# Moving the next image's value projections, their DRAM store and the per-image scale computation to later steps of the turn

A Trainium2 kernel in raw Bass, reviewed for correctness before it was run.

## The reference

~~~python
import numpy as np
import jax
import jax.numpy as jnp
def _softmax(x, axis=-1):
    return jax.nn.softmax(x, axis=axis)
def _gelu(x):
    return jax.nn.gelu(x, approximate=True)
def _silu(x):
    return jax.nn.silu(x)
def _sigmoid(x):
    return jax.nn.sigmoid(x)
def _layernorm(x, axis=-1, eps=1e-5):
    m = jnp.mean(x, axis=axis, keepdims=True)
    v = jnp.var(x, axis=axis, keepdims=True)
    return (x - m) / jnp.sqrt(v + eps)
def _scatter_add(tgt, idx, src, axis=0):
    return tgt.at[idx].add(src)
def _segment_sum(src, seg, n):
    return jax.ops.segment_sum(src, seg, n)
kernel_name = 'mk_conv_seq_d2_conv_nchw256_842cee'
def setup_inputs(seed: int = 0):
    np.random.seed(seed)
    _w = jnp.asarray
    def _rec_inputs():
        import jax
        import jax.numpy as jnp
        _gk = jax.random.key(seed)
        x = -0.0002928 + 1 * jax.random.normal(jax.random.fold_in(_gk, 1), (4, 256, 64, 64), jnp.float32)
        return x
    x = _rec_inputs()
    def _L0_conv_setup():
        import jax, jax.numpy as jnp
        import numpy as np
        B, C, H, W = (4, 256, 64, 64)
        CQK = C // 8
        key = jax.random.key(seed)
        ks = jax.random.split(key, 5)
        x = jax.random.normal(ks[0], (B, C, H, W), dtype=jnp.float32)
        Wq = jax.random.normal(ks[1], (CQK, C), dtype=jnp.float32) * (1.0 / np.sqrt(C))
        Wk = jax.random.normal(ks[2], (CQK, C), dtype=jnp.float32) * (1.0 / np.sqrt(C))
        Wv = jax.random.normal(ks[3], (C, C), dtype=jnp.float32) * (1.0 / np.sqrt(C))
        Wo = jax.random.normal(ks[4], (C, C), dtype=jnp.float32) * (1.0 / np.sqrt(C))
        gamma = jnp.ones((1,), dtype=jnp.float32)
        return {'x': x, 'Wq': Wq, 'Wk': Wk, 'Wv': Wv, 'Wo': Wo, 'gamma': gamma}
    _L0_conv_all = _L0_conv_setup()
    _L0_conv_in = {k: v for k, v in _L0_conv_all.items() if k in ('Wq', 'Wk', 'Wv', 'Wo', 'gamma', )}
    del _L0_conv_all
    def _L1_conv_setup():
        import jax, jax.numpy as jnp
        import numpy as np
        EPS = 1e-05
        def _bn(x, gamma, beta, mean, var):
            scale = gamma * jax.lax.rsqrt(var + EPS)
            return (x - mean[:, None, None]) * scale[:, None, None] + beta[:, None, None]
        def _prelu(x, alpha):
            a = alpha[0]
            return jnp.where(x >= 0, x, a * x)
        def _up2_nearest(x):
            return jnp.repeat(jnp.repeat(x, 2, axis=2), 2, axis=3)
        key = jax.random.key(seed)
        ks = jax.random.split(key, 12)
        B, C, H, W = (8, 256, 192, 192)
        x = jax.random.normal(ks[0], (B, C, H, W), dtype=jnp.float32)
        mag_w = jax.random.normal(ks[1], (C, C), dtype=jnp.float32) * (1.0 / np.sqrt(C))
        mag_b = jax.random.normal(ks[2], (C,), dtype=jnp.float32) * 0.01
        phase_w = jax.random.normal(ks[3], (2 * C, 2 * C), dtype=jnp.float32) * (1.0 / np.sqrt(2 * C))
        phase_b = jax.random.normal(ks[4], (2 * C,), dtype=jnp.float32) * 0.01
        mag_gamma = jnp.ones((C,), jnp.float32)
        mag_beta = jnp.zeros((C,), jnp.float32)
        mag_mean = jax.random.normal(ks[5], (C,), dtype=jnp.float32) * 0.1
        mag_var = jax.random.uniform(ks[6], (C,), jnp.float32, 0.5, 1.5)
        phase_gamma = jnp.ones((2 * C,), jnp.float32)
        phase_beta = jnp.zeros((2 * C,), jnp.float32)
        phase_mean = jax.random.normal(ks[7], (2 * C,), dtype=jnp.float32) * 0.1
        phase_var = jax.random.uniform(ks[8], (2 * C,), jnp.float32, 0.5, 1.5)
        alpha = jnp.full((1,), 0.25, jnp.float32)
        return {'x': x, 'mag_w': mag_w, 'mag_b': mag_b, 'phase_w': phase_w, 'phase_b': phase_b, 'mag_gamma': mag_gamma, 'mag_beta': mag_beta, 'mag_mean': mag_mean, 'mag_var': mag_var, 'phase_gamma': phase_gamma, 'phase_beta': phase_beta, 'phase_mean': phase_mean, 'phase_var': phase_var, 'alpha': alpha}
    _L1_conv_all = _L1_conv_setup()
    _L1_conv_in = {k: v for k, v in _L1_conv_all.items() if k in ('mag_w', 'mag_b', 'phase_w', 'phase_b', 'mag_gamma', 'mag_beta', 'mag_mean', 'mag_var', 'phase_gamma', 'phase_beta', 'phase_mean', 'phase_var', 'alpha', )}
    del _L1_conv_all
    return {
        "x": x,
        "L0_conv_Wq": _L0_conv_in["Wq"],
        "L0_conv_Wk": _L0_conv_in["Wk"],
        "L0_conv_Wv": _L0_conv_in["Wv"],
        "L0_conv_Wo": _L0_conv_in["Wo"],
        "L0_conv_gamma": _L0_conv_in["gamma"],
        "L1_conv_mag_w": _L1_conv_in["mag_w"],
        "L1_conv_mag_b": _L1_conv_in["mag_b"],
        "L1_conv_phase_w": _L1_conv_in["phase_w"],
        "L1_conv_phase_b": _L1_conv_in["phase_b"],
        "L1_conv_mag_gamma": _L1_conv_in["mag_gamma"],
        "L1_conv_mag_beta": _L1_conv_in["mag_beta"],
        "L1_conv_mag_mean": _L1_conv_in["mag_mean"],
        "L1_conv_mag_var": _L1_conv_in["mag_var"],
        "L1_conv_phase_gamma": _L1_conv_in["phase_gamma"],
        "L1_conv_phase_beta": _L1_conv_in["phase_beta"],
        "L1_conv_phase_mean": _L1_conv_in["phase_mean"],
        "L1_conv_phase_var": _L1_conv_in["phase_var"],
        "L1_conv_alpha": _L1_conv_in["alpha"],
    }
def reference(x, L0_conv_Wq, L0_conv_Wk, L0_conv_Wv, L0_conv_Wo, L0_conv_gamma, L1_conv_mag_w, L1_conv_mag_b, L1_conv_phase_w, L1_conv_phase_b, L1_conv_mag_gamma, L1_conv_mag_beta, L1_conv_mag_mean, L1_conv_mag_var, L1_conv_phase_gamma, L1_conv_phase_beta, L1_conv_phase_mean, L1_conv_phase_var, L1_conv_alpha):
    import jax
    import jax.numpy as jnp
    def _L0_conv_ref(x, Wq, Wk, Wv, Wo, gamma):
        import jax, jax.numpy as jnp
        import numpy as np
        B, C, H, W = (4, 256, 64, 64)
        CQK = C // 8
        b, c, h, w = x.shape
        n = h * w
        xf = x.reshape(b, c, n)
        q = jnp.einsum('qc,bcn->bqn', Wq, xf)
        k = jnp.einsum('qc,bcn->bqn', Wk, xf)
        v = jnp.einsum('vc,bcn->bvn', Wv, xf)
        scale = 1.0 / jnp.sqrt(jnp.asarray(q.shape[1], dtype=x.dtype))
        attn = jnp.einsum('bqn,bqm->bnm', q, k) * scale
        attn = jax.nn.softmax(attn, axis=-1)
        out = jnp.einsum('bvm,bnm->bvn', v, attn)
        out = out.reshape(b, c, h, w)
        out = jnp.einsum('oc,bchw->bohw', Wo, out)
        return gamma[0] * out + x
    def _L1_conv_ref(x, mag_w, mag_b, phase_w, phase_b, mag_gamma, mag_beta, mag_mean, mag_var, phase_gamma, phase_beta, phase_mean, phase_var, alpha):
        import jax, jax.numpy as jnp
        import numpy as np
        EPS = 1e-05
        def _bn(x, gamma, beta, mean, var):
            scale = gamma * jax.lax.rsqrt(var + EPS)
            return (x - mean[:, None, None]) * scale[:, None, None] + beta[:, None, None]
        def _prelu(x, alpha):
            a = alpha[0]
            return jnp.where(x >= 0, x, a * x)
        def _up2_nearest(x):
            return jnp.repeat(jnp.repeat(x, 2, axis=2), 2, axis=3)
        B, C, H, W = x.shape
        ph, pw = (H // 8, W // 8)
        nP = ph * pw
        p = x.reshape(B, C, ph, 8, pw, 8).transpose(0, 2, 4, 1, 3, 5).reshape(B * nP, C, 8, 8)
        low = p.reshape(B * nP, C, 4, 2, 4, 2).mean(axis=(3, 5))
        high = p - _up2_nearest(low)
        low = jnp.einsum('oc,nchw->nohw', mag_w, low) + mag_b[:, None, None]
        low = _prelu(_bn(low, mag_gamma, mag_beta, mag_mean, mag_var), alpha)
        hs = jnp.concatenate([high, jnp.roll(high, 1, axis=2)], axis=1)
        hs = jnp.einsum('oc,nchw->nohw', phase_w, hs) + phase_b[:, None, None]
        hs = _prelu(_bn(hs, phase_gamma, phase_beta, phase_mean, phase_var), alpha)
        high = hs[:, :C]
        out = _up2_nearest(low) + high
        out = out.reshape(B, ph, pw, C, 8, 8).transpose(0, 3, 1, 4, 2, 5).reshape(B, C, H, W)
        return out
    def _gn(v, G=32, eps=1e-5):
        B_, C_, H_, W_ = v.shape
        g = v.reshape(B_, G, C_ // G, H_, W_)
        m = jnp.mean(g, axis=(2, 3, 4), keepdims=True)
        s = jnp.var(g, axis=(2, 3, 4), keepdims=True)
        return ((g - m) / jnp.sqrt(s + eps)).reshape(v.shape)
    def _ln_c(v, eps=1e-6):
        m = jnp.mean(v, axis=1, keepdims=True)
        s = jnp.var(v, axis=1, keepdims=True)
        return (v - m) / jnp.sqrt(s + eps)
    def _ln_t(v, eps=1e-5):
        m = jnp.mean(v, axis=-1, keepdims=True)
        s = jnp.var(v, axis=-1, keepdims=True)
        return (v - m) / jnp.sqrt(s + eps)
    def _to_tokens(v):
        B_, C_, H_, W_ = v.shape
        return v.reshape(B_, C_, H_ * W_).transpose(0, 2, 1)
    def _from_tokens(t, like):
        B_, C_, H_, W_ = like.shape
        return t.transpose(0, 2, 1).reshape(B_, C_, H_, W_)
    x = _L0_conv_ref(x, L0_conv_Wq, L0_conv_Wk, L0_conv_Wv, L0_conv_Wo, L0_conv_gamma)
    x = _L1_conv_ref(x, L1_conv_mag_w, L1_conv_mag_b, L1_conv_phase_w, L1_conv_phase_b, L1_conv_mag_gamma, L1_conv_mag_beta, L1_conv_mag_mean, L1_conv_mag_var, L1_conv_phase_gamma, L1_conv_phase_beta, L1_conv_phase_mean, L1_conv_phase_var, L1_conv_alpha)
    return x
_drawn_inputs = setup_inputs
def setup_inputs(seed=0):
    import zlib
    import numpy as np
    out = dict(_drawn_inputs(seed))
    spreads = {'L1_conv_mag_gamma': (1.0, 0.2),
     'L1_conv_mag_beta': (0.0, 0.1),
     'L1_conv_phase_gamma': (1.0, 0.2),
     'L1_conv_phase_beta': (0.0, 0.1)}
    factors = {'L1_conv_mag_b': 6.008, 'L1_conv_phase_b': 6.689}
    for name, (base, spread) in spreads.items():
        noise = np.random.default_rng([zlib.crc32(name.encode()), seed]).standard_normal(out[name].shape)
        drawn = base * np.exp(spread * noise) if base else spread * noise
        out[name] = jnp.asarray(drawn.astype(out[name].dtype))
    for name, factor in factors.items():
        out[name] = (out[name] * factor).astype(out[name].dtype)
    return out
~~~

## The kernel before

This version passed the check below.

Parts that the change does not touch are left out, as marked.

~~~python
import concourse.bass as bass
from concourse import mybir
from contextlib import ExitStack
B, C, HW = 4, 256, 64 * 64
DQK = 32
CT = C // 128
CH = 512
NCH = HW // CH
MT = HW // 128
SUB = CH // 128
ALL = B * NCH
ROWS, WID = CH // 64, 64
LOWN = CH // 4
SCALE = DQK ** -0.5
EPS = 1e-5
SHIFT = 9.0
EVEN_FIRST = NCH // 2 + 1
UW = C + 1
LEAD = 2
ROUND_X, ROUND_CONV, SCAN, NEGATIVE, QUERIES = 9, 14, 20, 26, 27
DOUBLE = (11, 13, 15, 16, 18, 25)
ND, NK = MT // 2, MT // 2
TURNED = range(NCH // 2, NCH)
RING = 4
RISE = 6
UNITS = [("d", i) for i in range(RISE)]
for i in range(ND - RISE):
    UNITS += [("k", i), ("d", RISE + i)]
UNITS += [("k", k) for k in range(ND - RISE, NK)]
AT = {unit: t for t, unit in enumerate(UNITS)}
EXP_AT = [AT["k", k] - 5 for k in range(NK)]
LOW_AT = [AT["k", k] - (3 if k < ND - RISE else 4) for k in range(NK)]
MAXIMA = [(j, m) for j in range(SUB) for m in range(NCH) if m not in TURNED] + [(j, m) for m in TURNED for j in range(SUB)]
def slot_of(j, m):
    return (m - TURNED[0]) * SUB + j
class Plan:
    def __init__(self, steps, before=None):
        self.numbered, self.number = {}, {}
        for t, tasks in sorted(steps.items()):
# ... lines 40 to 42 left out
        assert len(self.number) % 2 == 0
        kind, turns = before or (None, 0)
        self.first = kind.first + turns if kind else 0
        self.start = kind.start + kind.uses * turns if kind else 0
def steps_with_maxima(steps, negmax_after=1):
    left = list(MAXIMA)
    t = 3
    while left:
        for _ in range(2 if t in DOUBLE else 1):
            j, m = left.pop(0)
            assert m not in TURNED or t > LOW_AT[slot_of(j, m)]
            steps.setdefault(t, []).append(("max", j, m))
        t += 1
    steps[t - 1 + negmax_after] = [("negmax",)]
    return steps
FULL = Plan(steps_with_maxima({0: [("kq",), ("u", 0)], 2: [("u", 1)], 5: [("y", 0)], 6: [("y", 1)], 20: [("low", 0)],
                               21: [("low", 1)], 22: [("high", 0)], 24: [("high", 1)]}, negmax_after=2))
LAST = Plan(steps_with_maxima({4: [("y", 0)], 5: [("y", 1)], 20: [("low", 0, 1)], 22: [("high", 0)], 24: [("high", 1)]}),
            before=(FULL, ALL - NCH))
FINAL = Plan({4: [("y", 0)], 5: [("y", 1)], 19: [("low", 0)], 20: [("low", 1)], 21: [("high", 0)], 23: [("high", 1)]},
             before=(LAST, NCH - 1))
TAIL = Plan({0: [("y", 0), ("y", 1), ("low", 0), ("low", 1), ("high", 0), ("high", 1)]}, before=(FINAL, 1))
MAXIMA_BY_KEYS = [(j, m) for m in range(NCH) for j in range(SUB)]
FIRST = [("wu", 0), ("wu", 1)] + [("max",) + jm for jm in MAXIMA_BY_KEYS] + [("negmax",)]
def attention_conv(nc, x, wqk, wv, wo, phase_w, mag_w, params, gamma, alpha, out, q_dram):
    f32, f32r, f16 = mybir.dt.float32, mybir.dt.float32r, mybir.dt.float16
    ALU, ACT, AX = mybir.AluOpType, mybir.ActivationFunctionType, mybir.AxisListType
    ds = bass.ds
    x_v = x.rearrange("b (t p) (k n) -> b k p t n", p=128, n=CH)
    out_v = out.rearrange("b (t p) (k n) -> b k p t n", p=128, n=CH)
    ctx = ExitStack()
    with ctx:
        def sb(name, shape, dt=f32):
            return ctx.enter_context(nc.sbuf_tensor(name, shape, dt))
        def sem(name):
            return ctx.enter_context(nc.semaphore(name))
# ... lines 79 to 85 left out
        uh_dram = nc.dram_tensor("uh_scratch", (NCH, 128, SUB * UW), f16, kind="Internal").ap()
        ul_dram = nc.dram_tensor("ul_scratch", (NCH, 128, SUB * C), f16, kind="Internal").ap()
# ... lines 88 to 145 left out
        O = [ctx.enter_context(nc.psum_tensor(f"O{i}", [128, 512], f32)) for i in range(SUB)]
        S = [ctx.enter_context(nc.psum_tensor(f"S{i}", [128, 512], f32)) for i in range(2)]
        M = [ctx.enter_context(nc.psum_tensor(f"M{i}", [128, 512], f32)) for i in range(2)]
        PK = [[O[0], O[1], O[2]], [O[3], S[0], S[1]]]
# ... lines 150 to 166 left out
        s_filled, probs_ready, lo_ready = sem("s_filled"), sem("probs_ready"), sem("lo_ready")
        slot_probs, slot_low, turn_seen = sem("slot_probs"), sem("slot_low"), sem("turn_seen")
        turned = [sem(f"turned{i}") for i in range(RING)]
        d_weighed, k_weighed, nmax_done, bias_ready = sem("d_weighed"), sem("k_weighed"), sem("nmax_done"), sem("bias_ready")
        pe_started = sem("pe_started")
        u_stored = sem("u_stored")
        u_direct_loaded, u_turned_loaded = sem("u_direct_loaded"), sem("u_turned_loaded")
        o02_out, o13_out, rs_step, on_ready = sem("o02_out"), sem("o13_out"), sem("rs_step"), sem("on_ready")
# ... lines 175 to 179 left out
        FB = (len(FIRST) + 1) // 2, len(FIRST) // 2
        def use(plan, g, n):
            return plan.uses * g + (FB[n % 2] + plan.start - plan.uses * plan.first + n // 2)
        def emptied(eng, plan, g, *tasks):
            for task in tasks:
                n = plan.number[task]
                eng.wait_ge(m_free[n % 2], use(plan, g, n) + 1)
        def kind_of(plan, kind):
            return [task for task in plan.number if task[0] == kind]
        def turns(eng, turn, before_image=None, before_last=None, image_end=None):
            inner = NCH - 1 if image_end else NCH
            with eng.Fori(0, B // 2 - 1) as pair_i:
                for parity in range(2):
                    if before_image:
                        before_image(pair_i * 2 + parity, parity)
                    with eng.Fori(0, inner) as c:
                        turn(pair_i * (2 * NCH) + parity * NCH + c, parity, c, FULL, scans=True)
                    if image_end:
                        image_end(pair_i * (2 * NCH) + parity * NCH + inner, parity, inner, scans=True)
            if before_image:
                before_image(B - 2, 0)
            with eng.Fori(0, inner) as c:
                turn((B - 2) * NCH + c, 0, c, FULL, scans=False)
            if image_end:
                image_end((B - 2) * NCH + inner, 0, inner, scans=False)
            if before_last:
                before_last()
            with eng.Fori(0, NCH - 1) as c:
                turn((B - 1) * NCH + c, 1, c, LAST, scans=False)
            turn(ALL - 1, 1, NCH - 1, FINAL, scans=False)
        HR = ROWS // 2
        def rows(buf, t, r):
            return buf[:, t, :, :].rearrange("p (h two) (w s) -> p two h w s", two=2, s=2)[:, r]
        def spread(buf, t):
            return buf[:, t, :].rearrange("p (h w a) -> p h w a", h=HR, a=1).to_broadcast([128, HR, WID // 2, 2])
        def split_frequencies(eng, ops, plan, g):
            emptied(eng, plan, g, ("y", 1))
            for t in range(CT):
                yp = y[:, t, :, :].rearrange("p r (w s) -> p s r w", s=2)
                ins = ops.tensor_tensor(pair[:, t, :, :], yp[:, 0], yp[:, 1], ALU.add)
            ins.then_inc(pairs_ready, 1)
            eng.wait_ge(pairs_ready, g + 1)
            pp = pair[:, :, :, :].rearrange("p t (h s) w -> p s (t h) w", s=2)
            ops.tensor_tensor(low4[:, :, :, :].rearrange("p t h w -> p (t h) w"), pp[:, 0], pp[:, 1],
                                    ALU.add).then_inc(low4_ready, 1)
            eng.wait_ge(low4_ready, g + 1)
            ops.tensor_tensor(low[:, :, :].rearrange("p t n -> p (t n)"),
                                    low4[:, :, :, :].rearrange("p t h w -> p (t h w)"),
                                    quarter[:, 0:1].to_broadcast([128, CT * LOWN]), ALU.mult).then_inc(low_ready, 1)
            eng.wait_ge(low_ready, g + 1)
            for t in range(CT):
                for r in range(2):
                    ins = ops.tensor_tensor(rows(high, t, r), rows(y, t, r), spread(low, t), ALU.subtract)
            ins.then_inc(high_ready, 1)
        def low_conv_in(eng, ops, g):
            eng.wait_ge(hh_ready, g + 1)
            for t in range(CT):
                for r in (0, HR):
                    ops.tensor_tensor(hl[:, t, 1 + r:1 + r + HR, :], high[:, t, r:r + HR, :],
                                            hh[:, t, 1 + r:1 + r + HR, :].bitcast(f32), ALU.subtract)
            ops.tensor_tensor(hl[:, :, 0, :], high[:, :, ROWS - 1, :], hh[:, :, 0, :].bitcast(f32), ALU.subtract)
            ops.tensor_tensor(ll[:, :, :], low[:, :, :], lh[:, :, :].bitcast(f32), ALU.subtract).then_inc(conv_in, 1)
        block = ctx.enter_context(nc.Block())
        @block.sync
        def _(sp):
# ... lines 245 to 277 left out
            sp.dma_start(xr[:, :, :], x_v[B - 1, NCH - 1]).then_inc(xr_loaded, 16)
            def turn_slot(g, k):
                sp.wait_ge(slot_low, NK * g + k + 1)
                sp.wait_ge(k_weighed, NK * g + k + 1)
# ... lines 282 to 284 left out
            def load_u(m, filled):
                sp.dma_start(uh_flat[:, m * SUB * UW:(m + 1) * SUB * UW], uh_dram[m]).then_inc(filled, 16)
                sp.dma_start(ul_flat[:, m * SUB * C:(m + 1) * SUB * C], ul_dram[m]).then_inc(filled, 16)
            def load_direct_u(g, m):
                sp.wait_ge(d_weighed, ND * g + SUB * (m + 1))
                load_u(m, u_direct_loaded)
# ... lines 291 to 293 left out
            def turn(g, parity, c, plan, scans, ends_image=False):
                slot = c if isinstance(c, int) else ds(c, 1)
                flat = (lambda dram: dram[slot]) if isinstance(c, int) else (lambda dram: dram[slot].rearrange("k q n -> (k q) n"))
                if plan is FULL:
                    sp.wait_ge(x_split[0], EVEN_FIRST + g)
                    gk = (g + 1 + NCH) % ALL
                    sp.dma_start(xb[:, :, :], x_v[ds(gk // NCH, 1), ds(gk % NCH, 1)]).then_inc(xb_loaded, 16)
                    sp.wait_ge(qsave_ready, NCH + g + 1)
                    sp.dma_start(flat(q_dram), qsave[96:128, :]).then_inc(qsave_free, 16)
                turn_slot(g, 0)
                if plan is not FINAL:
                    sp.wait_ge(qst_ready, g + 2)
                    if plan is FULL:
                        sp.wait_ge(qsave_free, 16 * (NCH + g + 2))
                    fetch_q((c + 2) % NCH if isinstance(c, int) else ds((c + 2) % NCH, 1))
                turn_slot(g, 1)
                if plan is FULL:
                    emptied(sp, plan, g, ("u", 1))
                    sp.dma_start(flat(uh_dram), uh_next_flat[:, :]).then_inc(u_stored, 16)
                    sp.dma_start(flat(ul_dram), ul_next_flat[:, :]).then_inc(u_stored, 16)
                sp.wait_ge(out_ready, g + 1)
                gp = (g + (ALL - 2)) % ALL
                sp.dma_start(out_v[ds(gp // NCH, 1), ds(gp % NCH, 1)], z[:, :, :]).then_inc(out_stored, 16)
                turn_slot(g, 2)
                if ends_image:
                    sp.wait_ge(u_stored, 32 * g + 64)
                    sp.sem_inc(turn_seen, 1)
                    load_direct_u(g, 0)
                turn_slot(g, 3)
                emptied(sp, plan, g, ("y", 1))
                if scans:
                    gs = (g + 2 * NCH) % ALL
                    sp.dma_start(xr[:, :, :], x_v[ds(gs // NCH, 1), ds(gs % NCH, 1)]).then_inc(xs_loaded, 16)
                else:
                    sp.dma_start(xr[:, :, :], x_v[ds(g // NCH, 1), ds(g % NCH, 1)]).then_inc(xr_loaded, 16)
                turn_slot(g, 4)
                if ends_image:
                    load_direct_u(g, 1)
                turn_slot(g, 5)
                turn_slot(g, 6)
                if ends_image:
                    load_turned_u(g, TURNED[0])
                turn_slot(g, 7)
                turn_slot(g, 8)
                if ends_image:
                    load_direct_u(g, 2)
                turn_slot(g, 9)
                turn_slot(g, 10)
                if ends_image:
                    load_turned_u(g, TURNED[1])
                turn_slot(g, 11)
                if scans:
                    sp.wait_ge(xs_scanned, g + 2)
                    sp.dma_start(xr[:, :, :], x_v[ds(g // NCH, 1), ds(g % NCH, 1)]).then_inc(xr_loaded, 16)
                turn_slot(g, 12)
                turn_slot(g, 13)
                if ends_image:
                    load_direct_u(g, 3)
                turn_slot(g, 14)
                turn_slot(g, 15)
                if ends_image:
                    load_turned_u(g, TURNED[2])
                    load_turned_u(g, TURNED[3])
            turns(sp, turn, image_end=lambda g, parity, c, scans: turn(g, parity, c, FULL, scans, ends_image=True))
            sp.wait_ge(out_ready, ALL + 1)
            sp.dma_start(out_v[B - 1, NCH - 2], z[:, :, :]).then_inc(out_stored, 16)
            for o in range(CT):
                sp.wait_ge(out_ready, ALL + 2 + o)
                sp.dma_start(out_v[B - 1, NCH - 1][:, o], z[:, o, :]).then_inc(out_stored, 16)
            sp.wait_ge(out_stored, 16 * (ALL + 2 + CT))
            sp.wait_ge(xb_loaded, 16 * (1 + ALL - NCH))
            sp.wait_ge(xs_loaded, 16 * (ALL - 2 * NCH))
            for i in range(RING):
                sp.wait_ge(turned[i], 16 * (1 + NK // RING * ALL))
            sp.wait_ge(u_stored, 32 * (1 + ALL - NCH))
            sp.wait_ge(u_direct_loaded, 16 + 128 * (B - 1))
            sp.wait_ge(u_turned_loaded, 16 + 128 * (B - 1))
# ... lines 371 to 374 left out
        def _(pe):
            def wide(bank, stat, mov, last=None):
                products = [(a, b) for pa, pb in ((0, 0), (0, 1), (1, 0)) for a, b in zip(stat[pa], mov[pb])]
                for i, (a, b) in enumerate(products):
# ... lines 379 to 423 left out
            def first_max(m, j):
                n = 2 + j
                pe.wait_ge(m_free[n % 2], SUB // 2 * m + n // 2)
                max_scores(M[n % 2], j, ds(m * CH, CH)).then_inc(m_filled[n % 2], 1)
            def first_projections(i, s, xs, with_maxima):
                m = 2 * i + s - 2
# ... lines 430 to 441 left out
            FIRST_X = ((0, (xbh, xbl)), (1, (odd_hi, odd_lo)))
# ... lines 443 to 457 left out
            def scores(g, parity, i):
# ... lines 459 to 461 left out
                nc.tensor.matmul(S[i % 2][:, :], kst[:, at:at + 128], qcur[:, :],
                                 start=True, stop=True).then_inc(s_filled, 1)
            def tasks(g, plan, keys_next, t):
                for n, task in plan.numbered.get(t, []):
# ... lines 466 to 514 left out
            def first_scores(g, parity, plan):
                pe.wait_ge(m_free[1], use(plan, g, 1))
                for t in range(LEAD):
                    scores(g, parity, t)
            def turn(g, parity, c, plan, scans):
                keys_next = pe.snap(((c + (parity * NCH + 1)) // NCH) % 2 * HW) if plan is not FINAL else None
                if plan is FULL:
# ... lines 522 to 551 left out
        def _(act):
# ... lines 553 to 564 left out
            nc.scalar.activation(wm[0][:, :, :], wraw_m, ACT.Copy).then_inc(conv_w_hi, 1)
            def take_projections(i, s, first=False):
                filled = 6 * i + 3 * s
                act.wait_ge(proj_filled, filled + 1)
                nc.scalar.activation(kst[0:96, ds((2 * i + s) * CH, CH)], PK[s][0][0:96, :], ACT.Copy).then_inc(proj_hi, 1)
                act.wait_ge(qsave_free, 16 * (2 * i + s + 1))
                nc.scalar.activation(qsave[96:128, :], PK[s][0][96:128, :], ACT.Copy).then_inc(qsave_ready, 1)
                if first:
                    act.wait_ge(scaled, 1)
                for hf in range(2):
                    act.wait_ge(proj_filled, filled + 2 + hf)
# ... lines 576 to 578 left out
            FIRST_HI = ((0, xbh[:, :, :]), (1, odd_hi))
# ... lines 580 to 587 left out
            with act.Fori(1, NCH // 2 - 1) as i:
                for s, hi in FIRST_HI:
                    take_projections(i, s)
                    nc.scalar.activation(hi, x0[s][:, ds(i + 1, 1)].rearrange("p i t n -> p (i t) n"), ACT.Copy).then_inc(x_hi[s], 1)
            take_projections(NCH // 2 - 1, 0)
            act.wait_ge(xb_loaded, 16)
# ... lines 594 to 615 left out
                nc.scalar.activation(pq[:, k % RING, 0, :], saved[:, k, :], ACT.Exp, scale=SCALE, bias=bias)
                nc.scalar.activation(saved[:, k, :], saved[:, k, :], ACT.Exp, scale=SCALE, bias=bias).then_inc(slot_probs, 1)
            def take(bank, task, g, parity, c):
                kind = task[0]
                if kind == "kq":
                    nc.scalar.activation(kst[0:96, ds(c * CH + (1 - parity) * HW, CH)], bank[0:96, :], ACT.Copy).then_inc(k_hi, 1)
                    act.wait_ge(qsave_free, 16 * (NCH + g + 1))
                    nc.scalar.activation(qsave[96:128, :], bank[96:128, :], ACT.Copy).then_inc(qsave_ready, 1)
                elif kind == "u":
                    act.wait_ge(u_stored, 32 * g + 32)
                    nc.scalar.activation(uh_next[:, 2 * task[1]:2 * task[1] + 2, 0:C],
                                         bank[:, :].rearrange("p (m n) -> p m n", n=C),
                                         ACT.Copy, scale=uscale[1 - parity][:, 0:1]).then_inc(u_hi, 1)
            def norm_low(bank, g, tiles, free):
                act.wait_ge(out_ready, g + 1)
                for i, o in enumerate(tiles):
                    ins = nc.scalar.activation(zlow[:, o, :], bank[:, i * LOWN:(i + 1) * LOWN], ACT.Identity,
                                               scale=bnA[:, 0, o:o + 1], bias=bnB[:, 0, o:o + 1])
                ins.then_inc(free, 1)
# ... lines 635 to 638 left out
            def round_conv(g):
                act.wait_ge(high_ready, g + 2)
                nc.scalar.activation(hh[:, :, 1:ROWS + 1, :], high[:, :, :, :], ACT.Copy)
                nc.scalar.activation(hh[:, :, 0, :], high[:, :, ROWS - 1, :], ACT.Copy)
                nc.scalar.activation(lh[:, :, :], low[:, :, :], ACT.Copy).then_inc(hh_ready, 1)
            def turn(g, parity, c, plan, scans):
                if plan is FULL:
                    copy_out(g, 0)
                probabilities(g, 0)
# ... lines 648 to 651 left out
                for t, (unit, i) in enumerate(UNITS):
# ... lines 653 to 657 left out
                    for n, task in plan.numbered.get(t, []):
                        bank = M[n % 2]
                        if task[0] in ("kq", "u", "low", "high"):
                            act.wait_ge(m_filled[n % 2], use(plan, g, n) + 1)
                        if task[0] == "low":
                            norm_low(bank, g, task[1:], m_free[n % 2])
                        elif task[0] == "high":
                            norm_high(bank, g, task[1], m_free[n % 2])
                        else:
                            take(bank, task, g, parity, c)
                    if t == 0:
                        probabilities(g, LEAD)
                    if t == 0 and plan is not FINAL:
                        act.wait_ge(m_free[1], use(plan, g, 1))
                        act.wait_ge(qraw_loaded, 16 * 3 * (g + 2))
                        nc.scalar.activation(qst[0:96, :], qraw[0:96, :], ACT.Copy).then_inc(q_hi, 1)
                    if t == ROUND_X and plan is FULL:
                        act.wait_ge(xb_loaded, (g + 2) * 16)
                        nc.scalar.activation(xbh[:, :, :], xb[:, :, :], ACT.Copy).then_inc(x_hi[0], 1)
                    if t == ROUND_CONV:
                        round_conv(g)
            def before_image(image, parity):
                act.wait_ge(scaled, image + 2)
            turns(act, turn, before_image)
            copy_out(ALL, 0)
            copy_out(ALL, 2)
            round_conv(ALL)
            for n, task in TAIL.numbered[0]:
                if task[0] != "y":
                    act.wait_ge(m_filled[n % 2], use(TAIL, ALL, n) + 1)
                    if task[0] == "low":
                        norm_low(M[n % 2], ALL, task[1:], m_free[n % 2])
                    else:
                        norm_high(M[n % 2], ALL, task[1], m_free[n % 2])
        @block.vector
        def _(dve):
# ... lines 694 to 700 left out
            nc.vector.memset(uh[:, :, C:C + 1], 1.0).then_inc(qsave_free, 16)
            nc.vector.memset(uh_next[:, :, C:C + 1], 1.0).then_inc(u_stored, 32)
            nc.vector.memset(ogain[:, :], 1.0).then_inc(xs_scanned, 1)
            nc.vector.memset(spare[:, 2:3], 0.0).then_inc(proj_free, 4)
            nc.vector.memset(spare[:, 3:4], 0.0).then_inc(k_weighed, RING)
# ... lines 706 to 711 left out
            nc.vector.tensor_scalar(kst[96:128, :], ident[96:128, 0:1].to_broadcast([32, 2 * HW]), 0.0,
                                    prod[96:128, 0:1], ALU.mult, ALU.add)
            done(nc.vector.tensor_scalar(losel[:, :], ident[:, 96:97], 1.0, None, ALU.subtract))
            dve.wait_ge(w_hi, 4)
            for s in range(4):
                src = slice(DQK, 2 * DQK) if s < 3 else slice(0, DQK)
                cols = slice(s * DQK, (s + 1) * DQK)
                nc.vector.tensor_tensor(wkq[1][:, :, cols], wraw_qk[:, :, src], wkq[0][:, :, cols].bitcast(f32),
                                        ALU.subtract).then_inc(w_split, 1)
            for n in range(CT):
                dve.wait_ge(wu_hi, n + 1)
                nc.vector.tensor_reduce(bnd[:, 1 + n:2 + n], M[n][:, 0:C], AX.X, ALU.max, apply_absolute_value=True)
                nc.vector.tensor_tensor(wu[1][:, n, :], M[n][:, 0:C], wu[0][:, n, :].bitcast(f32),
                                        ALU.subtract).then_inc(m_free[n], 1)
            def scan(at, xs, counted):
                nc.vector.tensor_reduce(at, xs.rearrange("p t n -> p (t n)"), AX.X, ALU.max,
                                        apply_absolute_value=True).then_inc(counted, 1)
            def find_scale(image, parity):
                nc.vector.tensor_reduce(bnd[:, 0:1], amax[:, parity, :], AX.X, ALU.max).then_inc(bound, 1)
                dve.wait_ge(reduced, image + 1)
                nc.vector.tensor_tensor(prod[:, :], bndall[:, 1:2], bndall[:, 2:3], ALU.max).then_inc(sstep, 1)
                dve.wait_ge(sstep, 3 * image + 1)
                nc.vector.tensor_tensor(prod[:, :], prod[:, :], bndall[:, 0:1], ALU.mult).then_inc(sstep, 1)
                dve.wait_ge(sstep, 3 * image + 2)
                nc.vector.tensor_scalar(prod[:, :], prod[:, :], C / 2.0 ** 15, 1e-30, ALU.mult, ALU.max).then_inc(sstep, 1)
                dve.wait_ge(sstep, 3 * image + 3)
                gain = ogain[:, ds(image, 1)]
                nc.vector.tensor_tensor(gain, prod[:, :], gam[:, :], ALU.mult)
                nc.vector.reciprocal(uscale[parity][:, :], prod[:, :]).then_inc(scaled, 1)
            for c in range(NCH):
                dve.wait_ge(x0_loaded[c], 16)
                scan(amax[:, 0, c:c + 1], x0[c % 2][:, c // 2], scanned0)
            dve.wait_ge(par_loaded, 3 * 16)
            dve.wait_ge(scanned0, NCH)
            find_scale(0, 0)
            def take_projection(i, s, step):
                dve.wait_ge(proj_hi, 6 * i + 3 * s + step + 1)
                if step == 0:
                    keys = kst[32:64, ds((2 * i + s) * CH, CH)]
                    nc.vector.tensor_tensor(keys, PK[s][0][32:64, :], keys.bitcast(f32), ALU.subtract).then_inc(proj_free, 1)
                else:
                    tiles = ds((2 * i + s) * SUB + 2 * (step - 1), 2)
                    nc.vector.scalar_tensor_tensor(ul[:, tiles, :], PK[s][step][:, :].rearrange("p (m n) -> p m n", n=C),
                                                   uscale[0][:, 0:1], uh[:, tiles, 0:C], ALU.mult, ALU.subtract)\
# ... lines 756 to 760 left out
            def partial_max(bank, j, m, free):
                nc.vector.tensor_reduce(pmax[:, j, ds(m, 1)], bank[:, :], AX.X, ALU.max).then_inc(free, 1)
            def saved_max(bank, j, m, free):
                nc.vector.tensor_scalar(saved[:, slot_of(j, m), :], bank[:, :], 0.0, None, ALU.add, ALU.max,
                                        accum_out=pmax[:, j, m:m + 1]).then_inc(free, 1)
            def maxima(count):
                nc.vector.tensor_reduce(nmax[:, :], pmax[:, :, :], AX.X, ALU.max, negate=True).then_inc(pmax_reduced, 1)
                dve.wait_ge(pmax_reduced, count)
                nc.vector.tensor_scalar(nmax[:, :], nmax[:, :], SHIFT / SCALE, None, ALU.add).then_inc(nmax_ready, 1)
                dve.wait_ge(nmax_ready, count)
                nc.vector.tensor_scalar(nbias[:, :], nmax[:, :], SCALE, None, ALU.mult).then_inc(bias_ready, 1)
            def start_q():
                nc.vector.tensor_copy(qcur[0:96, :], qst[0:96, :].bitcast(f32))
# ... lines 774 to 799 left out
            done(nc.vector.tensor_scalar(var[:, :, :], par[:, 4, :, :], EPS, None, ALU.add))
            nc.vector.tensor_scalar(al1[:, :], al1[:, :], 1.0, None, ALU.subtract).then_inc(var_ready, 1)
            with dve.Fori(1, NCH // 2 - 1) as i:
                for s in range(2):
# ... lines 804 to 827 left out
            dve.wait_ge(scanned, NCH)
            def copy_out(g, j):
                dve.wait_ge(k_weighed, NK * g + RING - SUB + j + 1)
                nc.vector.tensor_copy(oraw[:, j, :], O[j][:, 0:UW]).then_inc(o13_out, 1)
            def normalise(g):
                dve.wait_ge(o02_out, 2 * g + 2)
                dve.wait_ge(o13_out, 2 * g + 2)
                nc.vector.reciprocal(rs[:, :], oraw[:, :, C]).then_inc(rs_step, 1)
                dve.wait_ge(rs_step, 2 * g + 1)
                gain = ogain[:, B - 1:B] if isinstance(g, int) else ogain[:, ds((g + (ALL - 1)) % ALL // NCH, 1)]
                nc.vector.tensor_tensor(rs[:, :], rs[:, :], gain.to_broadcast([128, SUB]), ALU.mult).then_inc(rs_step, 1)
                dve.wait_ge(rs_step, 2 * g + 2)
                for j in range(SUB):
                    ins = nc.vector.tensor_scalar(oraw[:, j, 0:C], oraw[:, j, 0:C], rs[:, j:j + 1], None, ALU.mult)
                ins.then_inc(on_ready, 1)
            def low_probabilities(g, i):
                dve.wait_ge(probs_ready, ND * g + i + 1)
                nc.vector.tensor_tensor(pl[:, i % 4, :], p32[:, i % 2, :], ph[:, i % 4, :], ALU.subtract).then_inc(lo_ready, 1)
            def slot_low_probabilities(g, k):
# ... lines 847 to 855 left out
            def negative_parts(plan, g):
                emptied(dve, plan, g, *kind_of(plan, "low"))
                nc.vector.tensor_scalar(zlneg[:, :, :], zlow[:, :, :], 0.0, al1[:, 0:1], ALU.min, ALU.mult)
                emptied(dve, plan, g, *kind_of(plan, "high"))
                nc.vector.tensor_scalar(zneg[:, :, :], z[:, :, :], 0.0, al1[:, 0:1], ALU.min, ALU.mult).then_inc(zneg_ready, 1)
            def take(n, task, g, parity, c, plan):
# ... lines 862 to 867 left out
                elif kind == "u":
                    dve.wait_ge(u_hi, 2 * g + 1 + task[1])
                    tiles = slice(2 * task[1], 2 * task[1] + 2)
                    nc.vector.scalar_tensor_tensor(ul_next[:, tiles, :], bank[:, :].rearrange("p (m n) -> p m n", n=C),
                                                   uscale[1 - parity][:, 0:1], uh_next[:, tiles, 0:C], ALU.mult, ALU.subtract)\
                        .then_inc(free, 1)
                elif kind in ("y", "max", "negmax"):
                    dve.wait_ge(m_filled[n % 2], use(plan, g, n) + 1)
                    if kind == "y":
                        add_residual(bank, g, task[1], free)
                    elif kind == "max":
                        if task[2] in TURNED:
                            dve.wait_ge(slot_low, NK * g + slot_of(*task[1:]) + 1)
                            saved_max(bank, task[1], task[2], free)
                        else:
                            partial_max(bank, task[1], task[2], free)
                        if task[1:] == MAXIMA[-1]:
                            emptied(dve, plan, g, task)
                            maxima(g + 2)
                    else:
                        nc.vector.tensor_copy(nhi[96:128, :], bank[96:128, :]).then_inc(nhi_ready, 1)
            def finish_chunk(g):
                finish_q(M[1], g + 2, m_free[1])
            def turn(g, parity, c, plan, scans):
                if plan is not FULL:
                    low_probabilities(g, 0)
                copy_out(g, 1)
                copy_out(g, 3)
                if plan is FULL:
                    low_probabilities(g, 0)
                for t in range(MT):
                    if t == MT - 2 and plan is LAST:
                        finish_chunk(g)
                    if t + 1 < MT and UNITS[t + 1][0] == "d":
                        low_probabilities(g, UNITS[t + 1][1])
                    if t == (0 if plan is FULL else 1):
                        normalise(g)
                    if t == 1 and plan is not FINAL:
                        low_q(g + 2)
                    if t == SCAN and scans:
                        dve.wait_ge(xs_loaded, (g + 1) * 16)
                        scan(amax[:, parity, ds(c, 1)], xr[:, :, :], xs_scanned)
                    for n, task in plan.numbered.get(t, []):
                        take(n, task, g, parity, c, plan)
                    for k in range(NK):
                        if LOW_AT[k] == t:
                            slot_low_probabilities(g, k)
                    if t == NEGATIVE:
                        negative_parts(plan, g)
                    if t == QUERIES and plan is not FINAL:
                        dve.wait_ge(s_filled, ND * g + ND)
                        start_q()
                if plan is FULL:
                    finish_chunk(g)
            def before_image(image, parity):
                dve.wait_ge(xs_scanned, image * NCH + 1)
                find_scale(image + 1, 1 - parity)
            turns(dve, turn, before_image)
            copy_out(ALL, 1)
            copy_out(ALL, 3)
            normalise(ALL)
            for n, task in TAIL.numbered[0][:CT]:
                dve.wait_ge(m_filled[n % 2], use(TAIL, ALL, n) + 1)
                add_residual(M[n % 2], ALL, task[1], m_free[n % 2])
            dve.wait_ge(out_ready, ALL + 1)
            split_frequencies(dve, nc.vector, TAIL, ALL)
            low_conv_in(dve, nc.vector, ALL)
            emptied(dve, TAIL, ALL, *kind_of(TAIL, "low"))
            nc.vector.tensor_scalar(zlneg[:, :, :], zlow[:, :, :], 0.0, al1[:, 0:1], ALU.min, ALU.mult).then_inc(zneg_ready, 1)
            dve.wait_ge(zneg_ready, ALL + 1)
            nc.vector.tensor_tensor(zlow[:, :, :], zlow[:, :, :], zlneg[:, :, :], ALU.add).then_inc(prelu_ready, 1)
            for o in range(CT):
                emptied(dve, TAIL, ALL, ("high", o))
                nc.vector.tensor_scalar(zneg[:, o, :], z[:, o, :], 0.0, al1[:, 0:1], ALU.min, ALU.mult).then_inc(zneg_ready, 1)
                dve.wait_ge(zneg_ready, ALL + 2 + o)
# ... lines 943 to 949 left out
        def _(pool):
# ... lines 951 to 961 left out
            def low_x0(c):
                s = c % 2
                xs = x0[s][:, c // 2] if c < NCH else xb[:, :, :]
                low_x(s, (xbl[:, :, :], odd_lo)[s], xs, (xbh[:, :, :], odd_hi)[s], c // 2 + 1)
            def reduce_bound(image):
                pool.wait_ge(bound, image + 1)
                nc.gpsimd.tensor_tensor(bndspare[:, :], bnd[:, 0:1], bnd[:, 0:1], ALU.add)
                nc.gpsimd.partition_all_reduce(bndall[:, :], bnd[:, :], 128, bass.bass_isa.ReduceOp.max).then_inc(reduced, 1)
            low_x0(0)
            low_x0(1)
# ... lines 972 to 983 left out
            def add_up(g):
# ... lines 985 to 995 left out
                ins.then_inc(out_ready, 1)
            def turn(g, parity, c, plan, scans):
                split_frequencies(pool, nc.gpsimd, plan, g)
                if plan is FULL:
# ... lines 1000 to 1003 left out
def kernel(**inputs):
# ... lines 1005 to 1022 left out
    for name, v in laid.items():
        v = np.ascontiguousarray(v)
        arrays[f"in_{name}"] = v
        args.append(nc.dram_tensor(f"in_{name}", v.shape, mybir.dt.from_np(v.dtype), kind="ExternalInput").ap())
    args.append(nc.dram_tensor("out_y", (B, C, HW), mybir.dt.float32, kind="ExternalOutput").ap())
    args.append(nc.dram_tensor("q_scratch", (NCH, DQK, CH), mybir.dt.float32, kind="Internal").ap())
# ... lines 1029 to 1032 left out
~~~

## The change

The start of an image no longer stalls on the cross-partition bound. VectorE posts the bound before the image and finishes the scale at step 4 of the first turn, while GpSimd reduces in the meantime. The two value projections of the next image move from steps 0 and 2 to steps 7 and 8, so they come after the new scale. Their store to DRAM, the reloads at the end of an image and the rounding of the next x chunk move later to match. `turns` gains an `image_start` hook so that only the first turn of an image carries the scale work.

~~~diff
--- before.py
+++ after.py
@@ -16,9 +16,9 @@
 SHIFT = 9.0
 EVEN_FIRST = NCH // 2 + 1
 UW = C + 1
 LEAD = 2
-ROUND_X, ROUND_CONV, SCAN, NEGATIVE, QUERIES = 9, 14, 20, 26, 27
+ROUND_X, ROUND_CONV, SCAN, NEGATIVE, QUERIES, RESCALE = 10, 14, 20, 26, 27, 4
 DOUBLE = (11, 13, 15, 16, 18, 25)
 ND, NK = MT // 2, MT // 2
 TURNED = range(NCH // 2, NCH)
 RING = 4
@@ -54,9 +54,9 @@
             steps.setdefault(t, []).append(("max", j, m))
         t += 1
     steps[t - 1 + negmax_after] = [("negmax",)]
     return steps
-FULL = Plan(steps_with_maxima({0: [("kq",), ("u", 0)], 2: [("u", 1)], 5: [("y", 0)], 6: [("y", 1)], 20: [("low", 0)],
+FULL = Plan(steps_with_maxima({0: [("kq",)], 7: [("u", 0)], 8: [("u", 1)], 5: [("y", 0)], 6: [("y", 1)], 20: [("low", 0)],
                                21: [("low", 1)], 22: [("high", 0)], 24: [("high", 1)]}, negmax_after=2))
 LAST = Plan(steps_with_maxima({4: [("y", 0)], 5: [("y", 1)], 20: [("low", 0, 1)], 22: [("high", 0)], 24: [("high", 1)]}),
             before=(FULL, ALL - NCH))
 FINAL = Plan({4: [("y", 0)], 5: [("y", 1)], 19: [("low", 0)], 20: [("low", 1)], 21: [("high", 0)], 23: [("high", 1)]},
@@ -185,21 +185,25 @@
                 n = plan.number[task]
                 eng.wait_ge(m_free[n % 2], use(plan, g, n) + 1)
         def kind_of(plan, kind):
             return [task for task in plan.number if task[0] == kind]
-        def turns(eng, turn, before_image=None, before_last=None, image_end=None):
-            inner = NCH - 1 if image_end else NCH
+        def turns(eng, turn, before_image=None, before_last=None, image_start=None, image_end=None):
+            begin, inner = (1 if image_start else 0), (NCH - 1 if image_end else NCH)
             with eng.Fori(0, B // 2 - 1) as pair_i:
                 for parity in range(2):
                     if before_image:
                         before_image(pair_i * 2 + parity, parity)
-                    with eng.Fori(0, inner) as c:
+                    if image_start:
+                        image_start(pair_i * 2 + parity, pair_i * (2 * NCH) + parity * NCH, parity, scans=True)
+                    with eng.Fori(begin, inner) as c:
                         turn(pair_i * (2 * NCH) + parity * NCH + c, parity, c, FULL, scans=True)
                     if image_end:
                         image_end(pair_i * (2 * NCH) + parity * NCH + inner, parity, inner, scans=True)
             if before_image:
                 before_image(B - 2, 0)
-            with eng.Fori(0, inner) as c:
+            if image_start:
+                image_start(B - 2, (B - 2) * NCH, 0, scans=False)
+            with eng.Fori(begin, inner) as c:
                 turn((B - 2) * NCH + c, 0, c, FULL, scans=False)
             if image_end:
                 image_end((B - 2) * NCH + inner, 0, inner, scans=False)
             if before_last:
@@ -306,32 +310,29 @@
                     if plan is FULL:
                         sp.wait_ge(qsave_free, 16 * (NCH + g + 2))
                     fetch_q((c + 2) % NCH if isinstance(c, int) else ds((c + 2) % NCH, 1))
                 turn_slot(g, 1)
-                if plan is FULL:
-                    emptied(sp, plan, g, ("u", 1))
-                    sp.dma_start(flat(uh_dram), uh_next_flat[:, :]).then_inc(u_stored, 16)
-                    sp.dma_start(flat(ul_dram), ul_next_flat[:, :]).then_inc(u_stored, 16)
                 sp.wait_ge(out_ready, g + 1)
                 gp = (g + (ALL - 2)) % ALL
                 sp.dma_start(out_v[ds(gp // NCH, 1), ds(gp % NCH, 1)], z[:, :, :]).then_inc(out_stored, 16)
                 turn_slot(g, 2)
-                if ends_image:
-                    sp.wait_ge(u_stored, 32 * g + 64)
-                    sp.sem_inc(turn_seen, 1)
-                    load_direct_u(g, 0)
                 turn_slot(g, 3)
                 emptied(sp, plan, g, ("y", 1))
                 if scans:
                     gs = (g + 2 * NCH) % ALL
                     sp.dma_start(xr[:, :, :], x_v[ds(gs // NCH, 1), ds(gs % NCH, 1)]).then_inc(xs_loaded, 16)
                 else:
                     sp.dma_start(xr[:, :, :], x_v[ds(g // NCH, 1), ds(g % NCH, 1)]).then_inc(xr_loaded, 16)
                 turn_slot(g, 4)
+                turn_slot(g, 5)
+                if plan is FULL:
+                    emptied(sp, plan, g, ("u", 1))
+                    sp.dma_start(flat(uh_dram), uh_next_flat[:, :]).then_inc(u_stored, 16)
+                    sp.dma_start(flat(ul_dram), ul_next_flat[:, :]).then_inc(u_stored, 16)
+                turn_slot(g, 6)
                 if ends_image:
+                    load_direct_u(g, 0)
                     load_direct_u(g, 1)
-                turn_slot(g, 5)
-                turn_slot(g, 6)
                 if ends_image:
                     load_turned_u(g, TURNED[0])
                 turn_slot(g, 7)
                 turn_slot(g, 8)
@@ -352,8 +353,10 @@
                 turn_slot(g, 14)
                 turn_slot(g, 15)
                 if ends_image:
                     load_turned_u(g, TURNED[2])
+                    sp.wait_ge(u_stored, 32 * g + 64)
+                    sp.sem_inc(turn_seen, 1)
                     load_turned_u(g, TURNED[3])
             turns(sp, turn, image_end=lambda g, parity, c, scans: turn(g, parity, c, FULL, scans, ends_image=True))
             sp.wait_ge(out_ready, ALL + 1)
             sp.dma_start(out_v[B - 1, NCH - 2], z[:, :, :]).then_inc(out_stored, 16)
@@ -621,9 +624,11 @@
                     nc.scalar.activation(kst[0:96, ds(c * CH + (1 - parity) * HW, CH)], bank[0:96, :], ACT.Copy).then_inc(k_hi, 1)
                     act.wait_ge(qsave_free, 16 * (NCH + g + 1))
                     nc.scalar.activation(qsave[96:128, :], bank[96:128, :], ACT.Copy).then_inc(qsave_ready, 1)
                 elif kind == "u":
-                    act.wait_ge(u_stored, 32 * g + 32)
+                    if task[1] == 0:
+                        act.wait_ge(scaled, g // NCH + 2)
+                        act.wait_ge(u_stored, 32 * g + 32)
                     nc.scalar.activation(uh_next[:, 2 * task[1]:2 * task[1] + 2, 0:C],
                                          bank[:, :].rearrange("p (m n) -> p m n", n=C),
                                          ACT.Copy, scale=uscale[1 - parity][:, 0:1]).then_inc(u_hi, 1)
             def norm_low(bank, g, tiles, free):
@@ -675,11 +680,9 @@
                         act.wait_ge(xb_loaded, (g + 2) * 16)
                         nc.scalar.activation(xbh[:, :, :], xb[:, :, :], ACT.Copy).then_inc(x_hi[0], 1)
                     if t == ROUND_CONV:
                         round_conv(g)
-            def before_image(image, parity):
-                act.wait_ge(scaled, image + 2)
-            turns(act, turn, before_image)
+            turns(act, turn)
             copy_out(ALL, 0)
             copy_out(ALL, 2)
             round_conv(ALL)
             for n, task in TAIL.numbered[0]:
@@ -725,10 +728,11 @@
                                         ALU.subtract).then_inc(m_free[n], 1)
             def scan(at, xs, counted):
                 nc.vector.tensor_reduce(at, xs.rearrange("p t n -> p (t n)"), AX.X, ALU.max,
                                         apply_absolute_value=True).then_inc(counted, 1)
+            def bound_x(parity):
+                nc.vector.tensor_reduce(bnd[:, 0:1], amax[:, parity, :], AX.X, ALU.max).then_inc(bound, 1)
             def find_scale(image, parity):
-                nc.vector.tensor_reduce(bnd[:, 0:1], amax[:, parity, :], AX.X, ALU.max).then_inc(bound, 1)
                 dve.wait_ge(reduced, image + 1)
                 nc.vector.tensor_tensor(prod[:, :], bndall[:, 1:2], bndall[:, 2:3], ALU.max).then_inc(sstep, 1)
                 dve.wait_ge(sstep, 3 * image + 1)
                 nc.vector.tensor_tensor(prod[:, :], prod[:, :], bndall[:, 0:1], ALU.mult).then_inc(sstep, 1)
@@ -742,8 +746,9 @@
                 dve.wait_ge(x0_loaded[c], 16)
                 scan(amax[:, 0, c:c + 1], x0[c % 2][:, c // 2], scanned0)
             dve.wait_ge(par_loaded, 3 * 16)
             dve.wait_ge(scanned0, NCH)
+            bound_x(0)
             find_scale(0, 0)
             def take_projection(i, s, step):
                 dve.wait_ge(proj_hi, 6 * i + 3 * s + step + 1)
                 if step == 0:
@@ -833,9 +838,9 @@
                 dve.wait_ge(o02_out, 2 * g + 2)
                 dve.wait_ge(o13_out, 2 * g + 2)
                 nc.vector.reciprocal(rs[:, :], oraw[:, :, C]).then_inc(rs_step, 1)
                 dve.wait_ge(rs_step, 2 * g + 1)
-                gain = ogain[:, B - 1:B] if isinstance(g, int) else ogain[:, ds((g + (ALL - 1)) % ALL // NCH, 1)]
+                gain = ogain[:, ds((g + (ALL - 1)) % ALL // NCH, 1)]
                 nc.vector.tensor_tensor(rs[:, :], rs[:, :], gain.to_broadcast([128, SUB]), ALU.mult).then_inc(rs_step, 1)
                 dve.wait_ge(rs_step, 2 * g + 2)
                 for j in range(SUB):
                     ins = nc.vector.tensor_scalar(oraw[:, j, 0:C], oraw[:, j, 0:C], rs[:, j:j + 1], None, ALU.mult)
@@ -887,9 +892,9 @@
                     else:
                         nc.vector.tensor_copy(nhi[96:128, :], bank[96:128, :]).then_inc(nhi_ready, 1)
             def finish_chunk(g):
                 finish_q(M[1], g + 2, m_free[1])
-            def turn(g, parity, c, plan, scans):
+            def turn(g, parity, c, plan, scans, scale_of=None):
                 if plan is not FULL:
                     low_probabilities(g, 0)
                 copy_out(g, 1)
                 copy_out(g, 3)
@@ -903,8 +908,10 @@
                     if t == (0 if plan is FULL else 1):
                         normalise(g)
                     if t == 1 and plan is not FINAL:
                         low_q(g + 2)
+                    if t == RESCALE and scale_of is not None:
+                        find_scale(scale_of + 1, 1 - parity)
                     if t == SCAN and scans:
                         dve.wait_ge(xs_loaded, (g + 1) * 16)
                         scan(amax[:, parity, ds(c, 1)], xr[:, :, :], xs_scanned)
                     for n, task in plan.numbered.get(t, []):
@@ -920,10 +927,11 @@
                 if plan is FULL:
                     finish_chunk(g)
             def before_image(image, parity):
                 dve.wait_ge(xs_scanned, image * NCH + 1)
-                find_scale(image + 1, 1 - parity)
-            turns(dve, turn, before_image)
+                bound_x(1 - parity)
+            turns(dve, turn, before_image,
+                  image_start=lambda image, g, parity, scans: turn(g, parity, 0, FULL, scans, scale_of=image))
             copy_out(ALL, 1)
             copy_out(ALL, 3)
             normalise(ALL)
             for n, task in TAIL.numbered[0][:CT]:
~~~

## The check

The check is the build for the chip, then a run in the instruction-level simulator with its race detector on. The run must end, and the outputs must be finite and agree with the reference within bounds. The ways it can end:

A. it passes
B. a data race: two accesses to the same memory (SBUF, PSUM or DRAM) that nothing orders, a PSUM bank conflict among them
C. a semaphore race: a wait that different increments can meet, or an increment or clear that is not ordered with a wait and can change what the wait sees
D. deadlock or hang: instructions wait on each other for ever, whether the build finds the cycle, the simulator stops, or the run times out
E. NaN or inf turns up in an output or on the way
F. wrong values: finite, but they differ from the reference by more than the check allows
G. a read of memory that was never written or still holds another tile's data, or an access out of bounds
H. the build refuses the kernel: no space, an operand or instruction that the hardware rules do not allow, or a check of the builder such as low-precision accumulation
I. the chip stops the program with an error

## The review, before the run

**Task numbering and PSUM banks.** `FULL` still has 9 fixed tasks, 32 maxima and `negmax`: 42 tasks, 21 per bank. `LAST.start` and every `use()` offset therefore stay the same. The new order is kq 0, maxima 1 and 2, y0 3, max 4, y1 5, max 6, u0 7, max 8, u1 9, max 10. Both u tasks use M[1]. PE's u1 needs u0 freed, by ACT and then VectorE at step 7, and neither waits there for PE's step 8. `use(plan, g, 1)` in `first_scores` and in ACT's step 0 still means that the last turn's bank 1 is drained. Maxima keep their steps, so the `LOW_AT` assertion is unaffected.

**xbh/xbl reuse.** PE now reads them until step 8. ACT overwrites `xbh` at `ROUND_X` = 10, after its step 8 wait on `m_filled` for u1. GpSimd's `xbl` write waits for `x_hi`. Safe.

**Scale chain.** `bound` reaches image+2 in `before_image`, GpSimd reduces, and VectorE waits `reduced` ≥ image+2 at step 4. GpSimd's earlier work needs only the previous turn's `zneg_ready`, so no cycle is visible. `sstep` stands at 3·(image+1) on entry, as the waits expect. ACT waits `scaled` ≥ `g // NCH + 2`, the count after `find_scale(image + 1)`. VectorE's own u read of `uscale` follows `u_hi`, which follows that ACT wait, so the same-engine read-after-write is covered. The overwritten `uscale[1 - parity]` was last read two images earlier.

**ogain.** `normalise` now receives an integer g = 16 from `image_start`. The old shortcut would have chosen column 3; the new expression gives (16+31)%32//8 = 1. For g = 31 and 32 it gives 3. Correct.

**Loop trips.** Only VectorE passes `image_start`. It runs c = 0 separately and then `Fori(1, NCH)`, still eight turns per image. `bound_x(1 - parity)` reads the amax half that the previous image scanned. Literal c = 0 works in `ds(c, 1)`.

**uh_next/ul_next.** ACT waits `u_stored` ≥ 32g+32 at u0. u1 follows in program order, and VectorE's `ul_next` write follows `u_hi`. SP stores after `emptied(..., ("u", 1))`. Two DMAs share `u_stored`, but each wait asks for the full total, as the Trainium skill's DMA page requires.

**Reloads at image end, the least trusted place.** Slots 0, 1, 4, 2, 5, 3 and 6 are now loaded before `sp.wait_ge(u_stored, 32 * g + 64)`. Turns up to g−1 stored them. SP's `emptied` wait for u1 in turn g precedes the loads. That release follows VectorE's u1, which follows ACT's `u_stored` ≥ 32g+32. The ordering is transitive but complete. Slot 7, stored in turn g, is loaded only after the explicit wait. Overwriting uh and ul is still guarded by `d_weighed` and, in `load_turned_u`, presumably `k_weighed`; that body is not shown. The next image's stores come after PE's u1 at step 8, later than before.

**SP progress.** The store sits after `turn_slot(g, 5)`, where `slot_low` 5 comes at VectorE step 13, past u1. The load of slot 1 needs d7, PE step 9. No wait points forward.

**turn_seen.** Its increment moves from after slot 2 to after slot 15, behind `load_turned_u(g, TURNED[2])`, which should need k11 weighed (PE step 27). Any waiter would be in omitted code. A wait at the next image's start is harmless; a wait inside the image's last turn before step 27 would hang. The moved increment is given three times, which suggests the image boundary.

**Deadlock at steps 7 and 8.** ACT's unit-8 probabilities need VectorE's low part of unit 6, done at step 6. PE's u0 needs y1 freed at step 6. No cycle found.

**Numerics, shapes, space.** The arithmetic, layouts and buffers are unchanged.

A 0.79, B 0.06, C 0.02, D 0.07, E 0.01, F 0.02, G 0.01, H 0.02, I 0.00.

Forecast: A

## The result

The version passed the check. It also gave the right result on a Trainium2 chip.

## An earlier try

An earlier version of this change gave wrong values:

~~~text
output 0 (4, 256, 64, 64): relative error 1.917e+01 (under 2e-2 is asked for); farthest at (1, 61, 62, 56): 506.2427673339844 for 0.10648109763860703
~~~

From that version to this one:

~~~diff
--- before.py
+++ after.py
@@ -11,19 +11,19 @@
 ALL = B * NCH
 ROWS, WID = CH // 64, 64
 LOWN = CH // 4
 SCALE = DQK ** -0.5
 EPS = 1e-5
 SHIFT = 9.0
 EVEN_FIRST = NCH // 2 + 1
 UW = C + 1
 LEAD = 2
-ROUND_X, ROUND_CONV, SCAN, NEGATIVE, QUERIES, SCALE = 10, 14, 20, 26, 27, 4
+ROUND_X, ROUND_CONV, SCAN, NEGATIVE, QUERIES, RESCALE = 10, 14, 20, 26, 27, 4
 DOUBLE = (11, 13, 15, 16, 18, 25)
 ND, NK = MT // 2, MT // 2
 TURNED = range(NCH // 2, NCH)
 RING = 4
 RISE = 6
 UNITS = [("d", i) for i in range(RISE)]
 for i in range(ND - RISE):
     UNITS += [("k", i), ("d", RISE + i)]
 UNITS += [("k", k) for k in range(ND - RISE, NK)]
@@ -833,19 +833,19 @@
             dve.wait_ge(scanned, NCH)
             def copy_out(g, j):
                 dve.wait_ge(k_weighed, NK * g + RING - SUB + j + 1)
                 nc.vector.tensor_copy(oraw[:, j, :], O[j][:, 0:UW]).then_inc(o13_out, 1)
             def normalise(g):
                 dve.wait_ge(o02_out, 2 * g + 2)
                 dve.wait_ge(o13_out, 2 * g + 2)
                 nc.vector.reciprocal(rs[:, :], oraw[:, :, C]).then_inc(rs_step, 1)
                 dve.wait_ge(rs_step, 2 * g + 1)
-                gain = ogain[:, B - 1:B] if isinstance(g, int) else ogain[:, ds((g + (ALL - 1)) % ALL // NCH, 1)]
+                gain = ogain[:, ds((g + (ALL - 1)) % ALL // NCH, 1)]
                 nc.vector.tensor_tensor(rs[:, :], rs[:, :], gain.to_broadcast([128, SUB]), ALU.mult).then_inc(rs_step, 1)
                 dve.wait_ge(rs_step, 2 * g + 2)
                 for j in range(SUB):
                     ins = nc.vector.tensor_scalar(oraw[:, j, 0:C], oraw[:, j, 0:C], rs[:, j:j + 1], None, ALU.mult)
                 ins.then_inc(on_ready, 1)
             def low_probabilities(g, i):
                 dve.wait_ge(probs_ready, ND * g + i + 1)
                 nc.vector.tensor_tensor(pl[:, i % 4, :], p32[:, i % 2, :], ph[:, i % 4, :], ALU.subtract).then_inc(lo_ready, 1)
             def slot_low_probabilities(g, k):
@@ -903,19 +903,19 @@
                 for t in range(MT):
                     if t == MT - 2 and plan is LAST:
                         finish_chunk(g)
                     if t + 1 < MT and UNITS[t + 1][0] == "d":
                         low_probabilities(g, UNITS[t + 1][1])
                     if t == (0 if plan is FULL else 1):
                         normalise(g)
                     if t == 1 and plan is not FINAL:
                         low_q(g + 2)
-                    if t == SCALE and scale_of is not None:
+                    if t == RESCALE and scale_of is not None:
                         find_scale(scale_of + 1, 1 - parity)
                     if t == SCAN and scans:
                         dve.wait_ge(xs_loaded, (g + 1) * 16)
                         scan(amax[:, parity, ds(c, 1)], xr[:, :, :], xs_scanned)
                     for n, task in plan.numbered.get(t, []):
                         take(n, task, g, parity, c, plan)
                     for k in range(NK):
                         if LOW_AT[k] == t:
                             slot_low_probabilities(g, k)
~~~

## Which parts matter

Each of these was run through the same check:

- the change without its part at lines 310 to 333 (from `if plan is FULL:`) of the kernel before: passed the check
- the change without its part at lines 356 to 681 (from `load_turned_u(g, TURNED[3])`) of the kernel before: deadlocked ("DeadlockException: Deadlock detected! / simulate(): machine quiescent with 11 timeline(s) still parked — deadlock: /   core 0 I-1532: parked on DeviceAcquire { device: Engine { engine: PE, component: WAIT_STAGE }, role: OTHER, parts: DeviceParts { mask: 65535, mode: 0 } }")

## Why

The change moves work later without changing arithmetic or totals, and the later order needs ACT's `scaled` wait and the gain column to follow. The check passed and a Trainium2 chip gave the right result.

**ACT and the scale.** VectorE now calls `find_scale` at step 4 of an image's first turn. On its way there it passes `low_probabilities(g, 0)`, which waits on `probs_ready`. ACT calls `probabilities(g, 0)` at the head of its own turn. The old ACT `before_image` stood ahead of that call and waited `scaled` for `image + 2`. Had it stayed, ACT would wait for VectorE's step 4 while VectorE waits for ACT's first probabilities, already at image 0, where `find_scale(0, 0)` gives only 1 and 2 is needed. The change drops that hook and puts `act.wait_ge(scaled, g // NCH + 2)` in the u task at step 7.

The run without lines 356 to 681 deadlocked. That part also holds the image-end `sp.sem_inc(turn_seen, 1)`. The ACT cycle follows from the code order; the message, a parked PE instruction, does not name it.

**The gain column.** `image_start` hands VectorE a Python integer g = 16. The old `isinstance(g, int)` shortcut would take column 3 in `normalise`, which runs at step 0, before step 4 writes column 3. The column still holds the memset 1.0, while chunk 15 belongs to image 1. The new expression gives (16+31)%32//8 = 1.

The earlier try kept the shortcut. Its farthest error is at (1, 61, 62, 56): image 1, row 62, eight rows per chunk, so chunk 7, which is global chunk 15. That is the chunk normalised at g = 16.

**The constant's name.** The earlier try also bound `SCALE` to 4 at module level, replacing `DQK ** -0.5`. Softmax scale and bias both use it, so the result stays finite at the wrong temperature. `RESCALE` removes that. Both repairs came together; the runs do not divide the error between them.

**Scale before use.** VectorE's u read of `uscale` follows `u_hi`, which follows ACT's `scaled` wait, so the same-engine write is covered.

**Stores and reloads.** At u0 `u_stored` must reach 32g+32: 32 from the memset plus 32 for each of g earlier turns. Turn g's stores wait for u1, so they cannot fill that count early. The reloads follow the same u1 wait, and slot 7 follows `sp.wait_ge(u_stored, 32 * g + 64)`.

The run without lines 310 to 333 passed, so moving the store and early reloads is not needed to pass the check. In that run both the early and the late `sp.sem_inc(turn_seen, 1)` are given at each image end, and nothing failed.

**Banks.** `FULL` keeps 42 tasks, 21 per bank, so `LAST.start` and every `use()` base hold. An odd total is refused by `assert len(self.number) % 2 == 0`.

**Rounding x.** ACT rounds `xbh` at step 10, after its `m_filled` wait for u1 at step 8. By ACT's program order 8 or 9 would also do; a step before u1 would let ACT overwrite data PE may still read. Not run.

## On a chip

The result states that this version also gave the right output on a Trainium2 chip, so correctness there is shown for that run. Whether the later placement makes the kernel faster, and whether every run meets the same timing, rests on nothing shown.

## The review in hindsight

The forecast was right. The step that counted most was the check of `ogain`: g = 16 as an integer, the old shortcut choosing column 3, the new expression giving 1. The earlier try, which kept the shortcut, has its farthest error in exactly that chunk.

The full-total reading of `u_stored` and the transitive ordering of the reloads also agree with the pass.

One real gap: the review checked the count in ACT's `scaled` wait and looked for a cycle through GpSimd, but did not walk ACT's path to step 7 against VectorE's path to step 4. That is the pair for which the old wait position closes a cycle, and `low_probabilities(g, 0)` ahead of `find_scale` in VectorE's turn shows it. The possible hang that the review named was at `turn_seen`, whose increment now comes later. The pass of this version answers that worry for the check. The run without lines 310 to 333 kept the early increment as well, so it says nothing about the later place.

## What to carry to other kernels

When a producer moves from before a loop into its first trip, check that each consumer's wait comes after the work that the producer itself needs first, and still ahead of the consumer's first read; the run that kept the old ACT wait deadlocked. When a first trip is peeled out of a loop, look for `isinstance(g, int)` branches, since an index that used to be symbolic may now be a literal. Before adding a constant at module level, search for its name: a second binding can give finite wrong values.
